# A change to a kernel

A Trainium2 kernel in raw Bass. Each change is traced through the code before it is run; then its result is given, and at the end why.

## The inputs

From the reference program:

~~~python
kernel_name = 'mk_adaln_d1_jaxref_r8_6d157e'
~~~

The reference program's inputs, by name, type and shape:

~~~text
L0_attn_x: float32 [2, 1024, 128]
L0_attn_Wk: float32 [128, 128]
L0_attn_Wq: float32 [128, 128]
L0_attn_Wv: float32 [128, 128]
L0_attn_Wo: float32 [128, 128]
L0_attn_bo: float32 [128]
L0_attn_kln_w: float32 [8]
L0_attn_kln_b: float32 [8]
L0_attn_qln_w: float32 [8]
L0_attn_qln_b: float32 [8]
L0_ffn_router_w: float32 [128, 8]
L0_ffn_w1: float32 [8, 128, 512]
L0_ffn_b1: float32 [8, 512]
L0_ffn_w2: float32 [8, 512, 128]
L0_ffn_b2: float32 [8, 128]
L0_c: float32 [2, 128]
L0_wmod: float32 [128, 768]
~~~

## The kernel

This version passes the check below. Parts that the changes do not touch are left out, as marked.

~~~python
from contextlib import ExitStack
import concourse.bass as bass
from concourse import mybir
F32 = mybir.dt.float32
BF16 = mybir.dt.bfloat16
I32 = mybir.dt.int32
U32 = mybir.dt.uint32
ALU = mybir.AluOpType
ACT = mybir.ActivationFunctionType
AX = mybir.AxisListType
P = 128
EPS = 1e-5
NEG = -1e30
FAR = 1e6
Q_PART = [0, 0, 1, 0, 2, 1]
K_PART = [0, 1, 0, 2, 0, 1]
TERMS = len(Q_PART)
SAFE = 64.0
BF16_ONES = 1.0 + 0x3F80 / 2.0 ** 23
def adaln_block(nc, x, Wk, Wq, Wv, Wo, bo, kln_w, kln_b, qln_w, qln_b,
                router_w, w1, b1, w2, b2, c, wmod, out):
    B, T, D = x.shape
    HD = kln_w.shape[0]
    H = D // HD
    E = router_w.shape[1]
    F = w1.shape[2]
    FC = F // P
    NT = T // P
    TT = B * NT
    CAP = B * T // E
    NS = E * CAP
    SPE = CAP // P
    NP = H // 2
    SCALE = 1.0 / float(HD) ** 0.5
    XW = D + 4
    assert D == P and HD == 8 and E == 8 and NT == 8 and T * 4 == 8 * 512
    KM = TERMS * HD
    ON_POOL = 2 * (Q_PART.count(2) + K_PART.count(2) + K_PART.count(1))
    STACK_DMAS = [4 * TERMS - ON_POOL, 4 * TERMS]
    ALL_QUERIES = [[(0, 0, 4)], [(0, 4, 4)], [(1, 1, 3), (3, 3, 1)], [(1, 4, 4)],
                   [(2, 2, 2), (6, 6, 2)], [(2, 4, 4)], [(3, 4, 4)], [(4, 4, 4)], [(5, 5, 3), (7, 7, 1)]]
    FIRST_HALF = [[(0, 0, 4)], [(1, 1, 3), (3, 3, 1)], [(2, 2, 2)]]
    SECOND_HALF = [[(0, 4, 4)], [(1, 4, 4)], [(2, 4, 4)], [(3, 4, 4)], [(4, 4, 4)], [(5, 5, 3), (7, 7, 1)],
                   [(6, 6, 2)]]
    ROUNDS = ([(0, p, ALL_QUERIES, 0, NT) for p in range(NP)]
              + [(1, p, FIRST_HALF, 0, NT // 2) for p in range(NP)]
              + [(1, p, SECOND_HALF, NT // 2, NT // 2) for p in range(NP)])
    NR = len(ROUNDS)
    NU = [len(r[2]) for r in ROUNDS]
    FIRST = [sum(NU[:r]) for r in range(NR + 1)]
    WHERE = [(r, u) for r in range(NR) for u in range(NU[r])]
    TOTAL = len(WHERE)
    TOKEN_UNIT = {9: 4, 3: 1, 7: 5}
    def masked(n):
        r, u = WHERE[n]
        return any(j == i0 for j, i0, _ in ROUNDS[r][2][u])
    def width(n):
        r, u = WHERE[n]
        return sum(count for _, _, count in ROUNDS[r][2][u]) * P
    STAGES = TT // 4
    STEPS = ["turn", "project", "modulate", "turn_h", "logits", "counts"]
    ORDER = [(0, "turn"), (1, "turn"), (0, "project"), (0, "modulate"), (0, "turn_h"), (0, "logits"),
             (0, "counts"), (1, "project"), (1, "modulate"), (1, "turn_h"), (1, "logits"), (1, "counts"),
             (2, "turn"), (2, "project"), (2, "modulate"), (2, "turn_h"), (2, "logits"), (2, "counts")]
    ORDER += [(3, step) for step in STEPS]
    ON_PE = [step for step in ORDER if step[1] != "modulate"]
    SIDE = {(0, 2): ("parts", 0), (0, 6): ("parts", 1), (1, 2): ("parts", 2), (1, 6): ("parts", 3),
            (2, 2): ("rows", 0), (3, 2): ("bias", 0), (3, 6): ("bias", 1)}
    for item, at in zip(ORDER, ((9, 0), (16, 0), (16, 1), (16, 2), (17, 2), (17, 4), (18, 0), (18, 3), (19, 0),
                                (19, 4), (19, 6), (20, 2), (20, 5), (21, 0), (21, 1), (22, 1), (22, 3), (22, 5))):
        SIDE[at] = item
    assert B == 2 and NT == 8 and STAGES == 4 and len(set(SIDE)) == len(SIDE)
    ROUTER_EXP = {(18, 1): 0, (20, 3): 1, (23, 0): 2}
    SCATTERS = {18: 3, 19: 1, 20: 3, 21: 1, 22: 2, 23: 2}
    UNITS = [(half, e) for half in range(SPE) for e in range(E)]
    GROUP = E // 2
    NY = 4
    assert SPE == 2
    xs_dram = nc.dram_tensor("dispatched", [NS, XW], F32, kind="Internal").ap()
    xl_dram = nc.dram_tensor("dispatched_last", [NS, XW], F32, kind="Internal").ap()
    out_rows = out.rearrange("b t d -> (b t) d")
    with ExitStack() as ctx:
        def sb(name, shape, dt=F32):
            return ctx.enter_context(nc.sbuf_tensor(name, shape, dt))
        def ps(name, shape):
            return ctx.enter_context(nc.psum_tensor(name, shape, F32))
        def sem(name):
            return ctx.enter_context(nc.semaphore(name))
# ... lines 89 to 99 left out
        zeros = sb("zeros", [P, XW * SPE])
        epsc = sb("epsc", [P, 1])
        warm = sb("warm", [P, 1])
        xt = sb("xt", [P, TT, D])
        wst = sb("wst", [P, 2, D])
        wmean = sb("wmean", [P, 2 * H])
# ... lines 106 to 131 left out
        bst = sb("bst", [P, NT, 6])
        mv = sb("mv", [P, NT, 2])
        nw = sb("nw", [P, 4, NT])
        xn = sb("xn", [P, NT, D])
        hT = sb("hT", [P, T])
        sq = sb("sq", [P, 2, 512])
        var = sb("var", [P, 4, 64])
        std = sb("std", [P, 256])
        rstd = sb("rstd", [P, 256])
        qkn = sb("qkn", [P, NT, 2, D])
        qkf = sb("qkf", [P, 2, 512])
# ... lines 143 to 152 left out
        NPB = 4
# ... lines 154 to 171 left out
            "p (s e w) -> p s e w", s=SPE, e=E)
        back = sb("back", [P, SPE, E], U32)
        none = sb("none", [P, SPE, E])
        few = sb("few", [1, 2, E])
        late = sb("late", [1, 1], I32)
        xeT = sb("xeT", [P, 2, P])
        hid = qkn[:, :, :, :].rearrange("p t a d -> p (t a d)")[:, 0:2 * FC * P].rearrange("p (b f c) -> p b f c", b=2, f=FC)
        ye = sb("ye", [P, NY, D])
        yw = gsign[:, :, :, :].rearrange("p b i d -> p (b i) d")
        b2b = xn
        l_small = sem("l_small")
        l_wm = sem("l_wm")
        l_x = [sem(f"l_x{b}") for b in range(B)]
        l_qkv = sem("l_qkv")
        l_late = sem("l_late")
        l_ffn = sem("l_ffn")
        l_b2 = sem("l_b2")
        k_pool = sem("k_pool")
        c_T = sem("c_T")
        c_cp = sem("c_cp")
        c_exp = sem("c_exp")
        c_silu = sem("c_silu")
        c_mod = sem("c_mod")
        c_modc = sem("c_modc")
        w_qk = sem("w_qk")
# ... lines 197 to 200 left out
        n_std = sem("n_std")
        n_f = sem("n_f")
        n_a = sem("n_a")
        n_xn = sem("n_xn")
        n_T = sem("n_T")
        n_h = sem("n_h")
# ... lines 207 to 209 left out
        q_sq = sem("q_sq")
        q_var = sem("q_var")
        q_std = sem("q_std")
        q_n = sem("q_n")
        q_T = sem("q_T")
        q_f = sem("q_f")
# ... lines 216 to 218 left out
        k_st = [sem(f"k_st{b}") for b in range(B)]
        c_ep = sem("c_ep")
        k_qz = sem("k_qz")
        c_mc = sem("c_mc")
# ... lines 223 to 271 left out
        K_POOL = 4
        block = ctx.enter_context(nc.Block())
        def read_flag(engine, word, name):
            register = engine.alloc_register(name)
            engine.reg_load(register, word[0:1, 0:1])
            return engine.snap(register)
        def stack_part(engine, b, part, placed, sides=(0, 1)):
            for a in sides:
                order = (Q_PART, K_PART)[a]
                for g in range(2):
                    for n in range(TERMS):
                        if order[n] == part:
                            at = 64 * g + HD * n
                            engine.dma_start(stack[b][at:at + HD, a, :, :],
                                             parts[64 * g:64 * g + 64, a, part, :]).then_inc(placed, 16)
        @block.sync
        def _(sp):
            sp.dma_start(crow[:, :], c).then_inc(l_small, 16)
            sp.dma_start(xt[:, 0:NT, :], x[0].rearrange("(t p) d -> p t d", p=P)).then_inc(l_x[0], 16)
            for n, v in enumerate((qln_w, qln_b, kln_w, kln_b)):
                sp.dma_start(lnr[n:n + 1, :], v.rearrange("(a s) -> a s", a=1)).then_inc(l_small, 16)
            sp.dma_start(b1r[:, :], b1).then_inc(l_small, 16)
            sp.dma_start(wm[:, :], wmod).then_inc(l_wm, 16)
            for n, w in enumerate((Wq, Wk)):
                sp.dma_start(wst[:, n, :], w).then_inc(l_qkv, 16)
            sp.dma_start(wv[:, :], Wv).then_inc(l_qkv, 16)
            for n, v in enumerate((qln_w, qln_b, kln_w, kln_b)):
                sp.dma_start(lnb[:, n, :], v.rearrange("(a s) -> a s", a=1)).then_inc(l_late, 16)
            for b in range(1, B):
                sp.dma_start(xt[:, b * NT:(b + 1) * NT, :],
                             x[b].rearrange("(t p) d -> p t d", p=P)).then_inc(l_x[b], 16)
            sp.dma_start(wo[:, :], Wo).then_inc(l_late, 16)
            sp.dma_start(bob[:, :], bo.partition_broadcast(P)).then_inc(l_late, 16)
            sp.dma_start(rw[:, :], router_w).then_inc(l_late, 16)
            def stack_shift(b):
                sp.wait_ge(m_p, 3 * (b + 1))
                for g in range(2):
                    for n in range(3):
                        at = 64 * g + KM + n
                        sp.dma_start(stack[b][at:at + 1, 0, :, :],
                                     mparts[NP * g:NP * g + NP, n, :]).then_inc(m_d[b], 16)
            sp.wait_ge(k_st[0], 1)
            sp.wait_ge(q_r, 3)
# ... lines 315 to 340 left out
            def write_result(r):
                sp.wait_ge(t_v, ORDER.index((r, "project")) + 1)
                b, t0 = divmod(4 * r, NT)
                sp.dma_start(out[b].rearrange("(t p) d -> p t d", p=P)[:, t0:t0 + 4, :],
                             xt[:, 4 * r:4 * r + 4, :]).then_inc(f_o, 16)
            def read_rows(rows, into, half, done):
                for g in range(2):
                    experts = slice(GROUP * g, GROUP * (g + 1))
                    sp.dma_start(into[:, half, experts, :], rows.rearrange(
                        "(e s p) w -> p s e w", s=SPE, p=P)[:, half, experts, :]).then_inc(done[2 * half + g], 16)
# ... lines 351 to 369 left out
        def _(pool):
            chain = [0]
            def link(ins):
                chain[0] += 1
                ins.then_inc(g_ch, 1)
                pool.wait_ge(g_ch, chain[0])
            def fill_stack(b):
                for a, value in enumerate((0.0, BF16_ONES)):
                    ins = nc.gpsimd.memset(stack[b][:, a, :, :].rearrange("p h t -> p (h t)").bitcast(F32), value)
                ins.then_inc(k_st[b], 1)
# ... lines 380 to 403 left out
            def third_parts():
                for n in range(4):
                    half, a = divmod(n, 2)
                    pool.wait_ge(q_2, n + 1)
                    nc.gpsimd.tensor_tensor(parts[:, a, 2, 512 * half:512 * half + 512], res[:, n % 2, :],
                                            parts[:, a, 1, 512 * half:512 * half + 512],
                                            ALU.subtract).then_inc(q_3, 1)
            def scatter(t):
                stage = t // 4
                if t % 4 == 0:
                    pool.wait_ge(t_v, ORDER.index((stage, "counts")) + 1)
                nc.gpsimd.indirect_dma_start(
                    out=(xl_dram if stage == STAGES - 1 else xs_dram)[:, :],
                    out_offset=bass.IndirectOffsetOnAxis(ap=slot[:, t:t + 1], axis=0),
                    in_=h2[:, t % NT, :], in_offset=None, bounds_check=NS - 1,
                    oob_is_err=False).then_inc(d_d[stage], 16)
            def mask_units():
                sent = 0
                for n in range(TOTAL):
                    r, u = WHERE[n]
                    if masked(n):
                        pool.wait_ge(s_exp, n + 1)
                        at = 0
                        for j, i0, count in ROUNDS[r][2][u]:
                            if j == i0:
                                v = pbuf[n % NPB][:, :, at:at + P]
                                ins = nc.gpsimd.affine_select(
                                    out=v, in_=v, compare_op=ALU.is_ge, fill=0.0, base=0,
                                    pattern=[[0, 2], [1, P]], channel_multiplier=-1)
                            at += count * P
                        ins.then_inc(s_mask, 1)
                    if u == NU[r] - 1 and r in SCATTERS:
# ... lines 436 to 454 left out
                        ap=back[:, half, e:e + 1], axis=0),
                    in_=ye[:, n % NY, :], in_offset=None, bounds_check=B * T - 1,
                    oob_is_err=False, compute_op=ALU.add).then_inc(y_d[n % NY], 16)
        @block.scalar
        def _(act):
            act.wait_ge(c_cp, 1)
            nc.scalar.activation(silu[:, 0, :], cT[:, :], ACT.Exp, scale=-1.0).then_inc(c_exp, 1)
            def token_std(count, tiles):
                act.wait_ge(n_mv, count)
                nc.scalar.activation(nw[:, 0, tiles], mv[:, tiles, 1], ACT.Sqrt, bias=epsc[:, :]).then_inc(n_std, 1)
            act.wait_ge(c_ep, 1)
            nc.scalar.activation(warm[:, :], epsc[:, :], ACT.Sqrt).then_inc(a_ch, 1)
            token_std(1, slice(0, NT))
            act.wait_ge(c_modc, 1)
            def router_exp(stage):
                act.wait_ge(t_l, stage + 1)
                tiles = slice(4 * (stage % 2), 4 * (stage % 2) + 4)
                nc.scalar.activation(rt[:, 1, tiles, :], rt[:, 0, tiles, :], ACT.Exp).then_inc(t_e, 1)
            def modulate(b, half, src):
                act.wait_ge(n_T, 2 * b + half + 1)
                if b:
                    act.wait_ge(q_mm, 4)
                    act.wait_ge(v_mm, 2)
                nc.scalar.activation(hT[:, 512 * half:512 * half + 512], src[:, :], ACT.Identity,
                                     bias=modc[:, 0, b:b + 1], scale=modc[:, 1, b:b + 1]).then_inc(n_h, 1)
            def squares(b):
                for n in range(4):
                    act.wait_ge(q_mm, 4 * b + n + 1)
                    if 4 * b + n >= 2:
                        act.wait_ge(q_var, 4 * b + n - 1)
                    nc.scalar.activation(sq[:, n % 2, :], psS[n // 2][:, n % 2, :],
                                         ACT.Square).then_inc(q_sq, 1)
                act.wait_ge(q_var, 4 * b + 4)
                act.wait_ge(c_ep, 1)
                if b:
                    act.wait_ge(q_n, 4)
                nc.scalar.activation(std[:, :], var[:, :, :].rearrange("p a c -> p (a c)"), ACT.Sqrt,
                                     bias=epsc[:, :], scale=1.0 / HD).then_inc(q_std, 1)
            def copy_v(b, src):
                for n in range(2):
                    act.wait_ge(v_mm, 2 * b + n + 1)
                    t0 = b * NT + 4 * n
                    nc.scalar.activation(v9[:, t0:t0 + 4, :, 0:HD],
                                         src[n][:, :].rearrange("p (t h s) -> p t h s", t=4, h=H),
                                         ACT.Copy).then_inc(v_cp, 1)
            def second(n):
                half, a = divmod(n, 2)
                act.wait_ge(q_r, n + 1)
                nc.scalar.activation(parts[:, a, 1, 512 * half:512 * half + 512], res[:, n % 2, :],
                                     ACT.Copy).then_inc(q_2, 1)
            for half in range(2):
                modulate(0, half, (psN, psM)[half])
            token_std(2, slice(0, NT))
            squares(0)
            copy_v(0, psO)
            act.wait_ge(n_f, 1)
            act.wait_ge(n_T, 2)
            for t in range(NT):
                ins = nc.scalar.activation(xn[:, t, :], xt[:, NT + t, :], ACT.Identity, bias=nw[:, 1, t:t + 1],
                                           scale=nw[:, 3, t:t + 1])
                if t % 4 == 3:
                    ins.then_inc(n_a, 1)
            for n in range(4):
                act.wait_ge(q_T, n + 1)
                if n >= 2:
                    act.wait_ge(q_r, n - 1)
                a = n % 2
                nc.scalar.activation(qkf[:, n % 2, :], (psN, psM)[n % 2][:, :], ACT.Identity,
                                     bias=lncol[:, 2 * a + 1:2 * a + 2],
                                     scale=lncol[:, 2 * a:2 * a + 1]).then_inc(q_f, 1)
                if n >= 1:
                    second(n - 1)
                if n == 3:
                    modulate(1, 0, psO[0])
            second(3)
            modulate(1, 1, psO[1])
            act.wait_ge(c_bs, 1)
            nc.scalar.activation(bsum[:, 4:6], bsum[:, 2:4], ACT.Sqrt).then_inc(c_bq, 1)
            squares(1)
            copy_v(1, (psN, psM))
            act.wait_ge(c_mr, 1)
            for b in range(B):
                ins = nc.scalar.activation(modr[:, b, :, :].rearrange("p a d -> p (a d)"), psO[b][:, :], ACT.Copy)
            ins.then_inc(c_mc, 1)
            for n in range(TOTAL):
                w = width(n)
                act.wait_ge(s_mm, n + 1)
                if n >= NPB:
                    act.wait_ge(s_pv, n - NPB + 1)
                nc.scalar.activation(pbuf[n % NPB][:, :, 0:w], psS[n % 2][:, :, 0:w], ACT.Exp).then_inc(s_exp, 1)
                if WHERE[n] in ROUTER_EXP:
                    router_exp(ROUTER_EXP[WHERE[n]])
            act.wait_ge(a_ch, 1)
            nc.scalar.activation(warm[:, :], epsc[:, :], ACT.Sqrt).then_inc(a_ch, 1)
            token_std(3, slice(4, NT))
            act.wait_ge(a_ch, 2)
            nc.scalar.activation(warm[:, :], epsc[:, :], ACT.Exp).then_inc(a_ch, 1)
            router_exp(STAGES - 1)
            for n, (half, e) in enumerate(UNITS):
                act.wait_ge(x_i, n // GROUP + 1)
                if n >= NY:
                    act.wait_ge(y_cp, n - NY + 1)
                nc.scalar.activation(yw[:, n % NY, :], modr[:, 0, 3, :], ACT.Copy,
                                     scale=xe[:, half, e, D + 1:D + 2]).then_inc(w_a, 1)
                act.wait_ge(h_mm, 2 * n + 1)
                if n >= 2:
                    act.wait_ge(y_mm, n - 1)
                for f in range(2):
                    ins = nc.scalar.activation(hid[:, n % 2, f, :], psS[n % 2][:, 0, P * f:P * f + P], ACT.Relu,
                                               bias=b1c[:, f, e:e + 1])
                ins.then_inc(h_a, 1)
        @block.vector
        def _(dve):
            chain = [0]
            V = nc.vector
            def link(ins):
                chain[0] += 1
                ins.then_inc(v_ch, 1)
                dve.wait_ge(v_ch, chain[0])
            def rsqrt(v, scale, a, y, t, r):
                link(V.tensor_scalar(a, v, scale, EPS, ALU.mult, ALU.add))
                link(V.tensor_scalar(t.bitcast(I32), a.bitcast(I32), 1, None, ALU.arith_shift_right))
                link(V.tensor_scalar(y.bitcast(I32), t.bitcast(I32), -1.0, float(0x5f3759df), ALU.mult, ALU.add))
                for i in range(3):
                    link(V.tensor_tensor(t, y, y, ALU.mult))
                    link(V.scalar_tensor_tensor(out=t, in0=a, scalar=-0.5, in1=t, op0=ALU.mult, op1=ALU.mult))
                    link(V.scalar_tensor_tensor(out=(r if i == 2 else y), in0=t, scalar=1.5, in1=y,
                                                op0=ALU.add, op1=ALU.mult))
            def tile_stats(src, tiles):
                for t in tiles:
                    ins = V.bn_stats(bst[:, t, :], src(t))
                link(ins)
            def tile_moments(tiles):
                for t in tiles:
                    ins = V.bn_aggr(mv[:, t, :], bst[:, t, :])
                return ins
            def tile_rstd(tiles, count):
                tile_moments(tiles).then_inc(n_mv, 1)
                dve.wait_ge(n_std, count)
                link(V.reciprocal(nw[:, 3, tiles.start:tiles.stop], nw[:, 0, tiles.start:tiles.stop]))
            def tile_rsqrt(t0, t1):
                link(tile_moments(range(t0, t1)))
                rsqrt(mv[:, t0:t1, 1], 1.0, *(nw[:, i, t0:t1] for i in range(4)))
            def normalised(b, half):
                for t in range(4 * half, 4 * half + 4):
                    ins = V.tensor_scalar(xn[:, t, :], xt[:, b * NT + t, :], mv[:, t, 0:1], nw[:, 3, t:t + 1],
                                          ALU.subtract, ALU.mult)
                ins.then_inc(n_xn, 1)
            V.memset(epsc[:, :], EPS).then_inc(c_ep, 1)
            for b in range(2):
                V.memset(psO[b][:, :], 0.0)
            dve.wait_ge(c_T, 1)
            V.tensor_copy(cT[:, :], psM[:, 0:B]).then_inc(c_cp, 1)
            V.tensor_copy(lnT[:, :], psM[0:HD, 4:8])
            V.tensor_copy(b1c[:, :, :].rearrange("p c e -> p (c e)"), psM[:, 32:32 + FC * E]).then_inc(c_cp, 1)
            dve.wait_ge(l_x[0], 16)
            tile_stats(lambda t: xt[:, t, :], range(NT))
            dve.wait_ge(c_exp, 1)
            link(V.tensor_scalar(silu[:, 1, :], silu[:, 0, :], 1.0, None, ALU.add))
            link(V.reciprocal(silu[:, 2, :], silu[:, 1, :]))
            V.tensor_tensor(sT[:, :], cT[:, :], silu[:, 2, :], ALU.mult).then_inc(c_silu, 1)
            tile_rstd(range(NT), 1)
            normalised(0, 0)
            normalised(0, 1)
            dve.wait_ge(c_mod, 1)
            V.tensor_copy(modc[:, 0, :], psM[:, 64:64 + B])
            V.tensor_scalar(modc[:, 1, :], psM[:, 64 + B:64 + 2 * B], 1.0, None, ALU.add)
            V.tensor_scalar(lncol[:, 0:2], psM[:, 72:74], SCALE, None, ALU.mult)
            V.tensor_copy(lncol[:, 2:4], psM[:, 74:76]).then_inc(c_modc, 1)
            dve.wait_ge(l_qkv, 48)
            link(V.tensor_reduce(wmean[:, :], wst[:, :, :].rearrange("p a (h s) -> p (a h) s", s=HD), AX.X, ALU.add))
            link(V.scalar_tensor_tensor(
                out=wcen[:, :, :].rearrange("p a (h s) -> p (a h) s", s=HD),
                in0=wmean[:, :].rearrange("p (h o) -> p h o", o=1).to_broadcast([P, 2 * H, HD]),
                scalar=-1.0 / HD, in1=wst[:, :, :].rearrange("p a (h s) -> p (a h) s", s=HD),
                op0=ALU.mult, op1=ALU.add))
            for a in range(2):
                ins = V.tensor_copy(wqk[:, a, :].rearrange("k (g s p) -> k g s p", g=2, s=HD),
                                    wcen[:, a, :].rearrange("k (p g s) -> k g s p", g=2, s=HD))
            ins.then_inc(w_qk, 1)
            dve.wait_ge(l_x[1], 16)
            dve.wait_ge(n_xn, 2)
            tile_stats(lambda t: xt[:, NT + t, :], range(NT))
            tile_moments(range(NT)).then_inc(n_mv, 1)
            dve.wait_ge(n_std, 2)
            link(V.reciprocal(nw[:, 3, :], nw[:, 0, :]))
            V.scalar_tensor_tensor(out=nw[:, 1, :], in0=mv[:, :, 0], scalar=-1.0, in1=nw[:, 3, :],
                                   op0=ALU.mult, op1=ALU.mult).then_inc(n_f, 1)
            def sums(b):
                for n in range(4):
                    dve.wait_ge(q_sq, 4 * b + n + 1)
                    V.tensor_reduce(var[:, n, :].rearrange("p (c h) -> p c h", h=NP),
                                    sq[:, n % 2, :].rearrange("p (c s h) -> p c h s", s=HD, h=NP),
                                    AX.X, ALU.add).then_inc(q_var, 1)
                dve.wait_ge(q_std, b + 1)
                link(V.reciprocal(rstd[:, :], std[:, :]))
            def scaled(n, src):
                V.tensor_tensor(
                    qkn[:, 2 * n:2 * n + 2, :, :].rearrange("p t a (g s h) -> p (t a g) s h", g=2, s=HD),
                    src.rearrange("p (c s h) -> p c s h", s=HD, h=NP),
                    rstd[:, 64 * n:64 * n + 64].rearrange("p (c o h) -> p c o h", o=1, h=NP).to_broadcast(
                        [P, 8, HD, NP]), ALU.mult).then_inc(q_n, 1)
            sums(0)
            for n in range(4):
                scaled(n, psS[n // 2][:, n % 2, :])
            for n in range(4):
                half, a = divmod(n, 2)
                dve.wait_ge(q_f, n + 1)
                first = parts[:, a, 0, 512 * half:512 * half + 512]
                link(V.tensor_copy(first, qkf[:, n % 2, :]))
                if n >= 2:
                    dve.wait_ge(q_3, n - 1)
                V.tensor_tensor(res[:, n % 2, :], qkf[:, n % 2, :], first, ALU.subtract).then_inc(q_r, 1)
            dve.wait_ge(l_late, 16 * 7)
            w_, b_ = lnb[:, 0:4:2, :], lnb[:, 1:4:2, :]
# ... lines 670 to 698 left out
            def split(n):
# ... lines 700 to 710 left out
                link(V.tensor_copy(first, qkf[:, n % 2, :]))
                link(V.tensor_tensor(res[:, n % 2, :], qkf[:, n % 2, :], first, ALU.subtract))
                link(V.tensor_copy(second, res[:, n % 2, :]))
                V.tensor_tensor(third, res[:, n % 2, :], second, ALU.subtract).then_inc(b_3, 1)
            def mod_rows():
                dve.wait_ge(c_mc, 1)
# ... lines 717 to 739 left out
            def add_bias(b):
                dve.wait_ge(c_modc, 2)
                xs = xt[:, b * NT:(b + 1) * NT, :]
                link(V.tensor_tensor(xs, xs, bog[:, b:b + 1, :].to_broadcast([P, NT, D]), ALU.add))
            def lay_q(r):
                b, p, _, t0, count = ROUNDS[r]
                if r == 0:
                    dve.wait_ge(k_qz, 1)
                if p == 0 and t0 == 0:
                    dve.wait_ge(st_d[b], 16 * STACK_DMAS[b])
                    dve.wait_ge(st_g, 16 * ON_POOL)
                if r >= 2:
                    dve.wait_ge(s_mm, FIRST[r - 1])
                cols = slice(t0 * P, (t0 + count) * P)
                V.tensor_copy(qz[0:64, r % 2, 0, cols], stack[b][0:64, 0, p, cols])
                V.tensor_copy(qz[64:128, r % 2, 1, cols], stack[b][64:128, 0, p, cols]).then_inc(q_z, 1)
            m_chain = [0]
            def m_link(ins):
                m_chain[0] += 1
                ins.then_inc(m_ch, 1)
                dve.wait_ge(m_ch, m_chain[0])
            def maxima(b):
# ... lines 762 to 765 left out
                for i in range(NT):
                    for h in range(H):
# ... lines 768 to 773 left out
                        V.tensor_tensor_reduce(out=mtmp[:, 0:w],
                                               in0=psS[m % 2][:, :, :].rearrange("p a c -> p (a c)")[:, 0:w],
                                               in1=mask[:, T - w:T], scale=1.0, scalar=-3e38,
                                               op0=ALU.add, op1=ALU.max,
                                               accum_out=mx[:, i, g * NP + p:g * NP + p + 1]).then_inc(m_rd, 1)
# ... lines 779 to 795 left out
                dve.wait_ge(m_p, 3 * b + 2)
                V.tensor_tensor(mparts[:, 2, :], mres[:, :], mparts[:, 1, :], ALU.subtract).then_inc(m_p, 1)
                dve.wait_ge(m_d[b], 16 * 6)
            def copy_sums(r):
                t0, count = ROUNDS[r][3:]
                cols = slice(t0 // 2 * P, (t0 + count) // 2 * P)
                dve.wait_ge(s_pv, FIRST[r + 1])
                if r >= 2:
                    dve.wait_ge(o_mm, r - 1)
                V.tensor_copy(ots[:, r % 2, cols], psO[r % 2][:, cols]).then_inc(o_cp, 1)
            def divide(r):
                b, p, _, t0, count = ROUNDS[r]
# ... lines 808 to 819 left out
            def router(stage, step):
# ... lines 821 to 838 left out
                if step == "modulate":
# ... lines 840 to 849 left out
                    link(V.memset(h2[:, tiles, D:XW], 0.0))
                    V.tensor_scalar(h2[:, tiles, D], tokid[:, t0:t0 + 4], 1.0, None, ALU.add).then_inc(t_v, 1)
                if step == "logits":
                    lg = psM[:, 0:4 * E].rearrange("p (t e) -> p t e", e=E)
                    link(V.tensor_reduce(ro[:, 0, tiles], lg, AX.X, ALU.max))
                    V.tensor_tensor(rt[:, 0, tiles, :], lg,
                                    ro[:, 0, tiles].rearrange("p (t o) -> p t o", o=1).to_broadcast([P, 4, E]),
                                    ALU.subtract).then_inc(t_l, 1)
                    dve.wait_ge(t_l, stage + 1)
                    link(V.scalar_tensor_tensor(out=rt[:, 2, tiles, :], in0=rt[:, 0, tiles, :], scalar=0.0,
# ... lines 860 to 892 left out
            def add_last(group):
                half, g = divmod(group, 2)
                experts = slice(GROUP * g, GROUP * (g + 1))
                dve.wait_ge(x_l[group], 16)
                V.tensor_tensor(xe[:, half, experts, :], xe[:, half, experts, :], xl[:, half, experts, :],
                                ALU.add).then_inc(x_s[half], 1)
                dve.wait_ge(x_s[half], g + 1)
            def number(group):
                half, g = divmod(group, 2)
                experts = slice(GROUP * g, GROUP * (g + 1))
                dve.wait_ge(x_d[group], 16)
                if half == 1:
                    add_last(group)
                V.tensor_scalar(none[:, half, experts], xe[:, half, experts, D], 0.0, FAR, ALU.is_le,
                                ALU.mult).then_inc(x_n, 1)
                dve.wait_ge(x_n, group + 1)
                V.scalar_tensor_tensor(out=back[:, half, experts], in0=xe[:, half, experts, D], scalar=-1.0,
                                       in1=none[:, half, experts], op0=ALU.add, op1=ALU.max).then_inc(x_i, 1)
            def take(n):
                dve.wait_ge(x_T, n + 1)
                if n >= 2:
                    dve.wait_ge(h_mm, 2 * (n - 1))
                V.tensor_copy(xeT[:, n % 2, :], psO[n % 2][:, 0:P]).then_inc(x_cp, 1)
# ... lines 916 to 921 left out
            def side(r, units):
                for u in units:
                    kind, k = SIDE.get((r, u), (None, 0))
                    if kind == "parts":
                        split(k)
                    elif kind == "rows":
                        mod_rows()
                    elif kind == "bias":
                        add_bias(k)
                    elif kind is not None:
                        router(kind, k)
# ... lines 933 to 966 left out
            def finish(n):
                half, e = UNITS[n]
                dve.wait_ge(y_mm, n + 1)
                if n == 0:
                    dve.wait_ge(l_b2, 16)
                if n >= NY:
                    dve.wait_ge(y_d[n % NY], 16 * (n // NY))
                link(V.tensor_tensor(ye[:, n % NY, :], (psN, psM)[n % 2][:, 0:D], b2b[:, e, :], ALU.add))
                V.tensor_tensor(ye[:, n % NY, :], ye[:, n % NY, :], yw[:, n % NY, :], ALU.mult).then_inc(y_cp, 1)
            def factor(n):
                half, e = UNITS[n]
                dve.wait_ge(w_a, n + 1)
                link(V.scalar_tensor_tensor(out=yw[:, n % NY, :], in0=modr[:, 1, 3, :],
                                            scalar=xe[:, half, e, D + 2:D + 3], in1=yw[:, n % NY, :],
                                            op0=ALU.mult, op1=ALU.add))
# ... lines 982 to 998 left out
        def _(pe):
            T_ = nc.tensor
# ... lines 1001 to 1007 left out
            ins.then_inc(c_T, 1)
            pe.wait_ge(c_silu, 1)
            pe.wait_ge(c_cp, 2)
            pe.wait_ge(l_wm, 16)
            for a in range(2):
                T_.matmul(psM[:, 64 + B * a:64 + B * a + B], wm[:, D * a:D * a + D], sT[:, :], start=True, stop=True)
            T_.matmul(psM[:, 72:76], e8[:, :], lnT[:, :], start=True, stop=True).then_inc(c_mod, 1)
            pe.wait_ge(n_xn, 1)
            for t in range(4):
                ins = T_.transpose(psN[:, P * t:P * t + P], xn[:, t, :], ident[:, :])
            ins.then_inc(n_T, 1)
            pe.wait_ge(c_modc, 1)
            pe.wait_ge(n_xn, 2)
            for t in range(4):
                ins = T_.transpose(psM[:, P * t:P * t + P], xn[:, 4 + t, :], ident[:, :])
            ins.then_inc(n_T, 1)
            def project_qk(dst, t0):
                for t in range(2):
                    at = (t0 + t) * P
                    ins = T_.matmul(dst[:, 256 * t:256 * t + 256], hT[:, at:at + P],
                                    wqk[:, :, :].rearrange("p a d -> p (a d)"), start=True, stop=True)
                return ins
            def project_v(dst, t0):
                for t in range(4):
                    at = (t0 + t) * P
                    ins = T_.matmul(dst[:, P * t:P * t + P], hT[:, at:at + P], wv[:, :], start=True, stop=True)
                return ins
            def transpose_qk(dst, half, a):
                for t in range(4):
                    ins = T_.transpose(dst[:, P * t:P * t + P], qkn[:, 4 * half + t, a, :], ident[:, :])
                return ins
# ... lines 1039 to 1042 left out
                    project_qk(psS[n // 2][:, n % 2, :], 2 * n).then_inc(q_mm, 1)
            for half in range(2):
                project_v(psO[half], 4 * half).then_inc(v_mm, 1)
            for n in range(4):
                half, a = divmod(n, 2)
                pe.wait_ge(q_n, 2 * half + 2)
                if n < 2:
                    pe.wait_ge(n_h, n + 1)
                else:
                    pe.wait_ge(q_f, n - 1)
                transpose_qk((psN, psM)[n % 2], half, a).then_inc(q_T, 1)
            for half in range(2):
                pe.wait_ge(n_a, half + 1)
                pe.wait_ge(v_cp, half + 1)
                for t in range(4):
                    ins = T_.transpose(psO[half][:, P * t:P * t + P], xn[:, 4 * half + t, :], ident[:, :])
                ins.then_inc(n_T, 1)
            pe.wait_ge(q_n, 4)
            for half in range(2):
                pe.wait_ge(n_h, 3 + half)
                for n in range(2 * half, 2 * half + 2):
                    project_qk(psS[n // 2][:, n % 2, :], 2 * n).then_inc(q_mm, 1)
            for half in range(2):
                pe.wait_ge(q_f, 3 + half)
                project_v((psN, psM)[half], 4 * half).then_inc(v_mm, 1)
# ... lines 1068 to 1071 left out
            def transpose_parts(n):
                half, a = divmod(n, 2)
                pe.wait_ge(q_n, 4 + 2 * half + 2)
                if n == 0:
                    pe.wait_ge(v_cp, 4)
                else:
                    pe.wait_ge(b_v, n)
                transpose_qk(psM, half, a).then_inc(b_pe, 1)
            def maxima(b):
                pe.wait_ge(st_d[b], 16 * STACK_DMAS[b])
                pe.wait_ge(st_g, 16 * ON_POOL)
                if b == 0:
                    pe.wait_ge(q_n, 8)
                else:
                    pe.wait_ge(s_exp, FIRST[NP])
# ... lines 1087 to 1113 left out
            def scores(n):
                r, u = WHERE[n]
                b, p, units = ROUNDS[r][:3]
                if n < 2:
                    pe.wait_ge(q_n, 8)
                else:
                    pe.wait_ge(s_exp, n - 1)
                if u == 0:
                    pe.wait_ge(q_z, r + 1)
                at = 0
                for j, i0, cnt in units[u]:
                    w = cnt * P
                    for g in range(2):
                        ins = T_.matmul(psS[n % 2][:, g, at:at + w], stack[b][:, 1, p, j * P:j * P + P],
                                        qz[:, r % 2, g, i0 * P:i0 * P + w], start=True, stop=True)
                    at += w
                ins.then_inc(s_mm, 1)
            def values(n):
# ... lines 1132 to 1136 left out
                if u == 0:
# ... lines 1138 to 1140 left out
                    if r >= 2:
                        pe.wait_ge(o_cp, r - 1)
                at = 0
                for j, i0, cnt in units[u]:
                    for par in range(2):
# ... lines 1146 to 1149 left out
                        for g in range(2):
                            r0 = 64 * par + 32 * g
                            src = pbuf[n % NPB][:, g, :].rearrange("p (t c) -> p t c", c=P)
                            a0 = at // P + tiles[0] - i0
                            dst = psO[r % 2][r0:r0 + HD + 1, tiles[0] // 2 * P:(tiles[0] // 2 + k) * P]
                            ins = T_.matmul(dst, v9[:, b * NT + j, 2 * p + g, :],
                                            src[:, a0:a0 + 2 * k - 1:2, :],
                                            start=(u == 0), stop=(u == len(units) - 1), skip_group_check=True,
                                            tile_position=(0, r0))
                    at += cnt * P
                ins.then_inc(s_pv, 1)
            def to_tokens(n):
                pe.wait_ge(o_cp, n + 1)
                if n == 0:
                    pe.wait_ge(v_cp, 4)
                else:
                    pe.wait_ge(o_n, n)
                t0, count = ROUNDS[n][3:]
                for i in range(t0 // 2, (t0 + count) // 2):
                    ins = T_.transpose(psN[:, P * i:P * i + P], ots[:, n % 2, P * i:P * i + P], ident[:, :])
                ins.then_inc(o_mm, 1)
            def router(stage, step):
# ... lines 1172 to 1174 left out
                h0 = 4 * (stage % 2)
                index = ORDER.index((stage, step))
                if index:
                    pe.wait_ge(t_v, index)
# ... lines 1179 to 1219 left out
            def rows_T(n):
                half, e = UNITS[n]
                pe.wait_ge(x_i, n // GROUP + 1)
                if n < 2:
                    pe.wait_ge(o_cp, NR)
                else:
                    pe.wait_ge(x_cp, n - 1)
                T_.transpose(psO[n % 2][:, 0:P], xe[:, half, e, 0:D], ident[:, :]).then_inc(x_T, 1)
# ... lines 1228 to 1278 left out
            def outputs(n):
                e = UNITS[n][1]
                pe.wait_ge(h_a, n + 1)
                pe.wait_ge(h_v, n + 1)
                if n < 2:
                    pe.wait_ge(t_v, len(ORDER))
                else:
                    pe.wait_ge(y_cp, n - 1)
                for f in range(FC):
                    ins = T_.matmul((psN, psM)[n % 2][:, 0:D], hid[:, n % 2, f, :], w2s[:, e, D * f:D * f + D],
                                    start=(f == 0), stop=(f == FC - 1))
                ins.then_inc(y_mm, 1)
# ... lines 1291 to 1298 left out
_INS = ["L0_attn_x", "L0_attn_Wk", "L0_attn_Wq", "L0_attn_Wv", "L0_attn_Wo", "L0_attn_bo", "L0_attn_kln_w",
        "L0_attn_kln_b", "L0_attn_qln_w", "L0_attn_qln_b", "L0_ffn_router_w", "L0_ffn_w1", "L0_ffn_b1",
        "L0_ffn_w2", "L0_ffn_b2", "L0_c", "L0_wmod"]
def kernel(**inputs):
# ... lines 1303 to 1308 left out
    for name in _INS:
        a = _np.ascontiguousarray(inputs[name])
        arrays[f"in_{name}"] = a
        args.append(nc.dram_tensor(f"in_{name}", a.shape, _mybir.dt.from_np(a.dtype), kind="ExternalInput").ap())
    shape = inputs["L0_attn_x"].shape
    args.append(nc.dram_tensor("out_0", shape, _mybir.dt.float32, kind="ExternalOutput").ap())
# ... lines 1315 to 1318 left out
~~~

## The check

Each version is built for the chip and then run in the instruction-level simulator with its race detector on. The run must end, and the outputs must be finite and agree with the reference within bounds. A version can fail by a data race, a semaphore race, a deadlock, NaN or inf, wrong values, a read of memory that it has not written, or a refusal by the build. The simulator fills memory that was never written with NaN and refuses most reads of bytes that still belong to an earlier tile.

## Change 1, to the kernel above

~~~diff
--- before.py
+++ after.py
@@ -66,11 +66,11 @@
     ON_PE = [step for step in ORDER if step[1] != "modulate"]
     SIDE = {(0, 2): ("parts", 0), (0, 6): ("parts", 1), (1, 2): ("parts", 2), (1, 6): ("parts", 3),
             (2, 2): ("rows", 0), (3, 2): ("bias", 0), (3, 6): ("bias", 1)}
-    for item, at in zip(ORDER, ((9, 0), (16, 0), (16, 1), (16, 2), (17, 2), (17, 4), (18, 0), (18, 3), (19, 0),
-                                (19, 4), (19, 6), (20, 2), (20, 5), (21, 0), (21, 1), (22, 1), (22, 3), (22, 5))):
+    for item, at in zip(ORDER, ((9, 0), (15, 0), (15, 2), (16, 0), (16, 6), (17, 1), (17, 3), (18, 0), (18, 1),
+                                (19, 1), (19, 3), (19, 6), (20, 2), (20, 4), (21, 0), (21, 6), (22, 1), (22, 4))):
         SIDE[at] = item
     assert B == 2 and NT == 8 and STAGES == 4 and len(set(SIDE)) == len(SIDE)
-    ROUTER_EXP = {(18, 1): 0, (20, 3): 1, (23, 0): 2}
+    ROUTER_EXP = {(17, 5): 0, (20, 0): 1, (22, 5): 2}
     SCATTERS = {18: 3, 19: 1, 20: 3, 21: 1, 22: 2, 23: 2}
     UNITS = [(half, e) for half in range(SPE) for e in range(E)]
     GROUP = E // 2
@@ -287,7 +287,9 @@
         @block.sync
         def _(sp):
             sp.dma_start(crow[:, :], c).then_inc(l_small, 16)
-            sp.dma_start(xt[:, 0:NT, :], x[0].rearrange("(t p) d -> p t d", p=P)).then_inc(l_x[0], 16)
+            for t0 in (0, NT // 2):
+                sp.dma_start(xt[:, t0:t0 + NT // 2, :],
+                             x[0].rearrange("(t p) d -> p t d", p=P)[:, t0:t0 + NT // 2, :]).then_inc(l_x[0], 16)
             for n, v in enumerate((qln_w, qln_b, kln_w, kln_b)):
                 sp.dma_start(lnr[n:n + 1, :], v.rearrange("(a s) -> a s", a=1)).then_inc(l_small, 16)
             sp.dma_start(b1r[:, :], b1).then_inc(l_small, 16)
@@ -464,7 +466,14 @@
                 nc.scalar.activation(nw[:, 0, tiles], mv[:, tiles, 1], ACT.Sqrt, bias=epsc[:, :]).then_inc(n_std, 1)
             act.wait_ge(c_ep, 1)
             nc.scalar.activation(warm[:, :], epsc[:, :], ACT.Sqrt).then_inc(a_ch, 1)
+            def normalise(b, half):
+                act.wait_ge(n_f, b + 1)
+                for t in range(4 * half, 4 * half + 4):
+                    ins = nc.scalar.activation(xn[:, t, :], xt[:, b * NT + t, :], ACT.Identity,
+                                               bias=nw[:, 1, t:t + 1], scale=nw[:, 3, t:t + 1])
+                ins.then_inc(n_a, 1)
             token_std(1, slice(0, NT))
+            normalise(0, 1)
             act.wait_ge(c_modc, 1)
             def router_exp(stage):
                 act.wait_ge(t_l, stage + 1)
@@ -484,12 +493,15 @@
                         act.wait_ge(q_var, 4 * b + n - 1)
                     nc.scalar.activation(sq[:, n % 2, :], psS[n // 2][:, n % 2, :],
                                          ACT.Square).then_inc(q_sq, 1)
-                act.wait_ge(q_var, 4 * b + 4)
-                act.wait_ge(c_ep, 1)
-                if b:
-                    act.wait_ge(q_n, 4)
-                nc.scalar.activation(std[:, :], var[:, :, :].rearrange("p a c -> p (a c)"), ACT.Sqrt,
-                                     bias=epsc[:, :], scale=1.0 / HD).then_inc(q_std, 1)
+                for half in range(2):
+                    act.wait_ge(q_var, 4 * b + 2 * half + 2)
+                    if half == 0:
+                        act.wait_ge(c_ep, 1)
+                        if b:
+                            act.wait_ge(q_n, 4)
+                    nc.scalar.activation(std[:, 128 * half:128 * half + 128],
+                                         var[:, 2 * half:2 * half + 2, :].rearrange("p a c -> p (a c)"), ACT.Sqrt,
+                                         bias=epsc[:, :], scale=1.0 / HD).then_inc(q_std, 1)
             def copy_v(b, src):
                 for n in range(2):
                     act.wait_ge(v_mm, 2 * b + n + 1)
@@ -507,13 +519,9 @@
             token_std(2, slice(0, NT))
             squares(0)
             copy_v(0, psO)
-            act.wait_ge(n_f, 1)
             act.wait_ge(n_T, 2)
-            for t in range(NT):
-                ins = nc.scalar.activation(xn[:, t, :], xt[:, NT + t, :], ACT.Identity, bias=nw[:, 1, t:t + 1],
-                                           scale=nw[:, 3, t:t + 1])
-                if t % 4 == 3:
-                    ins.then_inc(n_a, 1)
+            normalise(1, 0)
+            normalise(1, 1)
             for n in range(4):
                 act.wait_ge(q_T, n + 1)
                 if n >= 2:
@@ -595,11 +603,9 @@
             def tile_rsqrt(t0, t1):
                 link(tile_moments(range(t0, t1)))
                 rsqrt(mv[:, t0:t1, 1], 1.0, *(nw[:, i, t0:t1] for i in range(4)))
-            def normalised(b, half):
-                for t in range(4 * half, 4 * half + 4):
-                    ins = V.tensor_scalar(xn[:, t, :], xt[:, b * NT + t, :], mv[:, t, 0:1], nw[:, 3, t:t + 1],
-                                          ALU.subtract, ALU.mult)
-                ins.then_inc(n_xn, 1)
+            def offsets():
+                V.scalar_tensor_tensor(out=nw[:, 1, :], in0=mv[:, :, 0], scalar=-1.0, in1=nw[:, 3, :],
+                                       op0=ALU.mult, op1=ALU.mult).then_inc(n_f, 1)
             V.memset(epsc[:, :], EPS).then_inc(c_ep, 1)
             for b in range(2):
                 V.memset(psO[b][:, :], 0.0)
@@ -607,15 +613,19 @@
             V.tensor_copy(cT[:, :], psM[:, 0:B]).then_inc(c_cp, 1)
             V.tensor_copy(lnT[:, :], psM[0:HD, 4:8])
             V.tensor_copy(b1c[:, :, :].rearrange("p c e -> p (c e)"), psM[:, 32:32 + FC * E]).then_inc(c_cp, 1)
-            dve.wait_ge(l_x[0], 16)
-            tile_stats(lambda t: xt[:, t, :], range(NT))
+            for half in range(2):
+                dve.wait_ge(l_x[0], 16 * (half + 1))
+                tile_stats(lambda t: xt[:, t, :], range(4 * half, 4 * half + 4))
             dve.wait_ge(c_exp, 1)
             link(V.tensor_scalar(silu[:, 1, :], silu[:, 0, :], 1.0, None, ALU.add))
             link(V.reciprocal(silu[:, 2, :], silu[:, 1, :]))
             V.tensor_tensor(sT[:, :], cT[:, :], silu[:, 2, :], ALU.mult).then_inc(c_silu, 1)
             tile_rstd(range(NT), 1)
-            normalised(0, 0)
-            normalised(0, 1)
+            offsets()
+            for t in range(4):
+                ins = V.tensor_scalar(xn[:, t, :], xt[:, t, :], mv[:, t, 0:1], nw[:, 3, t:t + 1],
+                                      ALU.subtract, ALU.mult)
+            ins.then_inc(n_xn, 1)
             dve.wait_ge(c_mod, 1)
             V.tensor_copy(modc[:, 0, :], psM[:, 64:64 + B])
             V.tensor_scalar(modc[:, 1, :], psM[:, 64 + B:64 + 2 * B], 1.0, None, ALU.add)
@@ -633,21 +643,23 @@
                                     wcen[:, a, :].rearrange("k (p g s) -> k g s p", g=2, s=HD))
             ins.then_inc(w_qk, 1)
             dve.wait_ge(l_x[1], 16)
-            dve.wait_ge(n_xn, 2)
+            dve.wait_ge(n_xn, 1)
+            dve.wait_ge(n_a, 1)
             tile_stats(lambda t: xt[:, NT + t, :], range(NT))
             tile_moments(range(NT)).then_inc(n_mv, 1)
             dve.wait_ge(n_std, 2)
             link(V.reciprocal(nw[:, 3, :], nw[:, 0, :]))
-            V.scalar_tensor_tensor(out=nw[:, 1, :], in0=mv[:, :, 0], scalar=-1.0, in1=nw[:, 3, :],
-                                   op0=ALU.mult, op1=ALU.mult).then_inc(n_f, 1)
+            offsets()
             def sums(b):
                 for n in range(4):
                     dve.wait_ge(q_sq, 4 * b + n + 1)
                     V.tensor_reduce(var[:, n, :].rearrange("p (c h) -> p c h", h=NP),
                                     sq[:, n % 2, :].rearrange("p (c s h) -> p c h s", s=HD, h=NP),
                                     AX.X, ALU.add).then_inc(q_var, 1)
-                dve.wait_ge(q_std, b + 1)
-                link(V.reciprocal(rstd[:, :], std[:, :]))
+                for half in range(2):
+                    dve.wait_ge(q_std, 2 * b + half + 1)
+                    cols = slice(128 * half, 128 * half + 128)
+                    link(V.reciprocal(rstd[:, cols], std[:, cols]))
             def scaled(n, src):
                 V.tensor_tensor(
                     qkn[:, 2 * n:2 * n + 2, :, :].rearrange("p t a (g s h) -> p (t a g) s h", g=2, s=HD),
@@ -1017,7 +1029,7 @@
                 ins = T_.transpose(psN[:, P * t:P * t + P], xn[:, t, :], ident[:, :])
             ins.then_inc(n_T, 1)
             pe.wait_ge(c_modc, 1)
-            pe.wait_ge(n_xn, 2)
+            pe.wait_ge(n_a, 1)
             for t in range(4):
                 ins = T_.transpose(psM[:, P * t:P * t + P], xn[:, 4 + t, :], ident[:, :])
             ins.then_inc(n_T, 1)
@@ -1052,7 +1064,7 @@
                     pe.wait_ge(q_f, n - 1)
                 transpose_qk((psN, psM)[n % 2], half, a).then_inc(q_T, 1)
             for half in range(2):
-                pe.wait_ge(n_a, half + 1)
+                pe.wait_ge(n_a, half + 2)
                 pe.wait_ge(v_cp, half + 1)
                 for t in range(4):
                     ins = T_.transpose(psO[half][:, P * t:P * t + P], xn[:, 4 * half + t, :], ident[:, :])
~~~

### Trace

1. The hunks, in order:
 - `SIDE` places for the 18 router items and the `ROUTER_EXP` keys move.
 - The load of `xt[:, 0:NT, :]` becomes two DMAs, both incrementing `l_x[0]`.
 - ACT gains `normalise`, which uses `n_f`, `n_a`, `xn` and `nw`. `normalise(0, 1)` takes over tiles 4..7 of batch 0.
 - `squares` splits the Sqrt over `std` and `var` into halves, so `q_std` rises twice per batch.
 - The batch 1 loop on ACT becomes `normalise(1, 0)` and `normalise(1, 1)`.
 - DVE replaces `normalised` with `offsets()` and one four-tile loop.
 - DVE statistics are taken in halves, waiting on `l_x[0]` at 16 and then 32.
 - Before the batch 1 statistics DVE waits `n_xn` 1 and `n_a` 1.
 - `sums` takes the reciprocal in halves.
 - PE waits `n_a` 1 for the second transposes and `half + 2` later.

2. `SIDE` and `ROUTER_EXP`. With NP = 8 there are 24 rounds: 9 units in rounds 0..7, 3 in rounds 8..15 and 7 in rounds 16..23. The new keys (15,0) and (15,2) lie within 3 units, and the largest unit later is 6. All 18 are distinct, and with the seven earlier ones they give 25 entries. They increase in ORDER.

3. Could an ACT router exponential block its own producer? Stage 0 logits sit at (17,1) and the exp at (17,5). Stage 1 has logits (19,3) and exp (20,0); stage 2 has (22,1) and (22,5). Each exp follows its `t_l` increment. Counts sit at (17,3), (19,6) and (22,4). If counts waits on `t_e`, PE must still reach the exp's unit. In `scores`, only `u == 0` waits on `q_z`, so PE can run from (17,3) to (17,5) without new DVE work. For (20,0) it depends on where `lay_q` is called. The side-call lines, router, values and divide are wholly or partly left out, so this stays unjudged beyond the printed waits.

4. Scatters. Stage 0 counts at (17,3) precede the first scatters at the end of round 18. Stage 1 counts at (19,6) precede the end of round 20, and stage 2 counts at (22,4) precede the end of round 22. Pool's wait `ORDER.index((stage, "counts")) + 1` can be met in each case.

5. New ACT `normalise(0, 1)`. It waits `n_f` 1. DVE reaches `offsets()` after `tile_rstd(range(NT), 1)`, which needs `n_std` 1 from the earlier `token_std(1, ...)`. There is no cycle. `nw[:, 3]` is linked before `offsets()` reads it, and the `n_f` increment sits on the write of `nw[:, 1]`. ACT reads both after that. The math is x*r + (-mean*r), the same as (x-mean)*r.

6. Reuse of `nw` and `mv` for batch 1. DVE waits `n_xn` 1 (its own readers of `mv`) and `n_a` 1 (ACT's readers of `nw[:, 1]` and `nw[:, 3]`) before `tile_moments` and the second reciprocal. `n_a` 1 comes from the last activation of `normalise(0, 1)`. ACT does not need batch 1 data before it gives that increment, so the wait closes.

7. `n_a` counts are 1 after batch 0 half 1, 2 after `normalise(1, 0)` and 3 after `normalise(1, 1)`. PE waits 1, then 2 for half 0 and 3 for half 1. For `xn` overwrites, ACT waits `n_T` 2, which covers both batch 0 transpose groups. `normalise(1, 0)` waits `n_f` 2, raised by the second `offsets()`. The counts match.

8. `q_std`. ACT increments to 1, 2 for batch 0 and 3, 4 for batch 1. DVE waits 2b+half+1, giving 1, 2, 3, 4. For half 0, ACT waits `q_var` 4b+2, so columns n = 0, 1 of `var` are written; half 1 waits 4b+4. DVE overwrites `var` for batch 1 only after `q_std` 2. ACT overwrites `std` for batch 1 only after `q_n` 4, which follows both reciprocals. Both reciprocals are linked before `scaled`. Every slice is 128 of 256 columns, and SBUF operands with a `[P,1]` bias are legal on ACT.

9. The split load. The lines are `for t0 in (0, NT // 2): sp.dma_start(xt[:, t0:t0 + NT // 2, :], ...).then_inc(l_x[0], 16)`. SP places no wait between t0 = 0 and t0 = 4, so both DMAs can be in flight with the same semaphore. Total increments are 32.

10. The consumer is `for half in range(2): dve.wait_ge(l_x[0], 16 * (half + 1))`. At half 0 DVE waits for 16 and then `bn_stats` reads `xt[:, 0..3, :]`. Which increments can make 16? The first DMA can give all 16. Both APs lead with 128 partitions, so k is 16 for each, and the second DMA's engines can supply part of the count as well. The Trainium skill's DMA page, "Why a DMA increments its semaphore by 16 and not by 1", states this hazard: with two DMAs in flight on one semaphore, a wait for the first multiple can pass before the first has fully landed, and each in-flight slot needs its own semaphore.

11. Does same-queue issue rescue it? Both are issued by SP. The "Queues, rings and completion order" part of that page says completion is not FIFO per issuing engine, and nothing orders DMAs across the 16 engines. No other wait between the DMAs and the half 0 `bn_stats` covers the first DMA: the only one on DVE, for `c_T`, counts PE's transposes into `psM`, before which PE waits for no count of `l_x[0]`. So the value 16 does not identify the first DMA.

12. How do the other printed loads stand? `l_qkv` is waited at 48 for three DMAs, `l_late` at 16 * 7 for seven and `m_d[b]` at 16 * 6 for six, all full totals. `read_rows` uses a separate `done[2 * half + g]` per transfer, and `y_d[n % NY]` is per slot. The wait at 16 out of 32 on `l_x[0]` is the only one among these below the total of the DMAs in flight, and it is new.

13. At half 1 the wait is 32, the full total, so tiles 4..7 are sound and so are ACT's later reads of `xt` through `n_f`. The fault is confined to the first four `bn_stats`. If a run delivers the DMAs in order, the values are right, so wrong numbers are not the likely first symptom.

14. Weighing. The rewritten handshakes `n_a`, `n_f` and `q_std` close. The router placement closes as far as it is printed. The remaining fault is the partial wait on `l_x[0]` that increments of two unordered DMAs can meet. It comes very early in the kernel, and the same fault also leaves the read of `xt` unordered. Because the wait itself is ambiguous, the forecast is a semaphore race reported first. A detector that treated one queue's DMAs as ordered would let it through, and that is the main doubt.

Verdict before the run: it fails with a semaphore race (chance of passing: 24 in 100).

### Result

The version failed with a semaphore race.

~~~text
SemaphoreRace: DVE (I-1282) waits for semaphore $102 l_x0 >= 16, which can be met by SP (I-53) (incremented it to 16) and also by SP (I-54) (incremented it to 32): on hardware the wait may pass after either.
~~~

## Trying a fix

Steps 9 to 12 found it. DVE (I-1282) is the half 0 wait for `l_x0` ($102) >= 16; SP's I-53 and I-54 are the two `xt` loads, counted to 16 and 32. Each load needs its own semaphore; an SP wait between them would undo their overlap.

~~~diff
--- before.py
+++ after.py
@@ -183,4 +183,5 @@
         l_wm = sem("l_wm")
         l_x = [sem(f"l_x{b}") for b in range(B)]
+        l_xh = sem("l_xh")
         l_qkv = sem("l_qkv")
         l_late = sem("l_late")
@@ -288,7 +289,7 @@
         def _(sp):
             sp.dma_start(crow[:, :], c).then_inc(l_small, 16)
-            for t0 in (0, NT // 2):
+            for t0, loaded in ((0, l_x[0]), (NT // 2, l_xh)):
                 sp.dma_start(xt[:, t0:t0 + NT // 2, :],
-                             x[0].rearrange("(t p) d -> p t d", p=P)[:, t0:t0 + NT // 2, :]).then_inc(l_x[0], 16)
+                             x[0].rearrange("(t p) d -> p t d", p=P)[:, t0:t0 + NT // 2, :]).then_inc(loaded, 16)
             for n, v in enumerate((qln_w, qln_b, kln_w, kln_b)):
                 sp.dma_start(lnr[n:n + 1, :], v.rearrange("(a s) -> a s", a=1)).then_inc(l_small, 16)
@@ -615,5 +616,5 @@
             V.tensor_copy(b1c[:, :, :].rearrange("p c e -> p (c e)"), psM[:, 32:32 + FC * E]).then_inc(c_cp, 1)
             for half in range(2):
-                dve.wait_ge(l_x[0], 16 * (half + 1))
+                dve.wait_ge((l_x[0], l_xh)[half], 16)
                 tile_stats(lambda t: xt[:, t, :], range(4 * half, 4 * half + 4))
             dve.wait_ge(c_exp, 1)
~~~

Each semaphore now receives one DMA's 16 increments and is waited at 16, so each wait names its load. One more semaphore is needed, probably within the 256 on the core, of which some are reserved. A left-out wait on `l_x[0]` would now cover only tiles 0..3. The larger doubt is the moved router schedule, whose left-out waits could hide a deadlock or a data race behind the first message; the printed handshakes `n_a`, `n_f` and `q_std` close. Chance of passing: 77 in 100.

The patched version passed the check.

The run confirms that the semaphore race is gone and that no fault hidden behind it shows in this check; the patched version was not run on a chip. The patch cures the fault: each load ends on its own semaphore, so each wait at 16 takes one DMA's full count. It adds no order between the loads, gives up no part of the change and costs one semaphore. The forecast's doubts rested on left-out lines; no such wait failed the check.

## Why change 1 failed

The Trainium skill's DMA page decides it: where k is 16, as for both loads here, a DMA's 16 increments come one by one from engines that finish independently, so a wait below the combined total of two DMAs in flight does not say which has landed.

The earlier kernel was protected by one DMA of all `NT` tiles and one wait for 16.

By that page a chip can be harmed (not run): `V.bn_stats` may read stale `xt` in tiles 0 to 3.

The trace in hindsight. The forecast was right, and by the true cause. Step 10 decided it, with step 11 ruling out issue order as a rescue. Steps 3 and 14 left the router placement open where it rested on left-out lines; the patched version keeps that placement and the new `n_a`, `n_f` and `q_std` handshakes, and passes the check. Step 14's doubt, that a detector might treat one queue's DMAs as ordered, is settled by the message for these two increments of `l_x[0]`: this one does not order them.

To carry over. When one DMA is split so that a consumer can start on the first piece, check whether the pieces share a semaphore while both are in flight: a wait for less than their full total does not say which piece has landed, even when one engine issues both.
